# Decayed linear attention gated by a top-4 mixture of experts

A Trainium2 kernel in Tile, and a series of changes to it. Each change is traced through the code, then its result is given.

Python generators emit the work in stages, and `both` interleaves two of them so that independent stages share the engines. `phase_a` normalizes 512 tokens of one batch, computes router logits, attention gates (stored to `sig_d`) and the shared expert; `routing()` then builds the token lists by matmuls over one-hot and sign factors, and `expert_units()` gathers rows, runs the experts and scatters with accumulation into `sum_d`. `attention(b)` runs chunked linear attention in groups of four heads, and `tail(b)` multiplies its projection by the SiLU of the expert sum and adds `x`. Weights and activations are split into a high and a low part so that three matmuls accumulate in a PSUM bank for most products with weights. Pools with a fixed number of slots for each tag hold the tiles, and dependencies taken from the traced order of reads and writes supply all semaphores.

## The inputs

The reference program's inputs, by name, type and shape:

~~~text
L0_attn_x: float32 [8, 512, 512]
L0_attn_Wq: float32 [512, 512]
L0_attn_Wk: float32 [512, 512]
L0_attn_Wv: float32 [512, 512]
L0_attn_Wo: float32 [512, 512]
L0_attn_Wg1: float32 [512, 32]
L0_attn_Wg2: float32 [32, 512]
L0_attn_norm_weight: float32 [512]
L0_ffn_gate_w: float32 [16, 512]
L0_ffn_Wg: float32 [16, 512, 128]
L0_ffn_Wu: float32 [16, 512, 128]
L0_ffn_Wd: float32 [16, 128, 512]
L0_ffn_sWg: float32 [512, 128]
L0_ffn_sWu: float32 [512, 128]
L0_ffn_sWd: float32 [128, 512]
L0_ffn_shared_gate_w: float32 [512, 1]
~~~

## The kernel

This version passes the check below.

~~~python
from contextlib import ExitStack
import numpy as np
import concourse.bass as bass
import concourse.tile as tile
from concourse import mybir
from concourse._compat import with_exitstack
F32 = mybir.dt.float32
F32R = mybir.dt.float32r
F16 = mybir.dt.float16
BF16 = mybir.dt.bfloat16
I32 = mybir.dt.int32
U32 = mybir.dt.uint32
AF = mybir.ActivationFunctionType
ALU = mybir.AluOpType
AX = mybir.AxisListType
P = 128
B, N, D = 8, 512, 512
T = B * N
NT = T // P
H, HD = 16, 32
G, HG = 4, 4
C = 128
NC = N // C
KC = D // P
E, F, TOPK = 16, 128, 4
DW = D + E
RK = HD
LN_EPS, RMS_EPS = 1e-5, 1e-6
BASE = 10000.0
NB = (T * TOPK + E * (P - 1)) // P
NB += NB % 2
NQUAD = (T * TOPK // P - 3 * E) // 4
NPAIR = (T * TOPK // P - E) // 2
NU = NPAIR + NB - 2 * NPAIR
NW = NU - NQUAD
SIZES = (4, 2, 1)
TS = 2 * P
LG0 = 96
NL = E + 1
POOL = (2,)
SHARED, BEFORE, MIDDLE, LAST = (0, 1, 2), (0, 1, 2, 3), (4, 5), (6, 7)
N_ROUTING, N_PAIRS, N_SINGLES, N_LEAD = 28, 37, 40, 14
N_ATT = 4 + NC // 2 + 5 * G - 2
SWAP = [(i + HD // 2) % HD for i in range(HD)]
def shape_constants():
    f = np.float32
    c = {}
    lam = -(f(2.0) ** (f(-8.0) * (np.arange(H, dtype=f) + f(1.0)) / f(H))).astype(f)
    i = np.arange(C, dtype=f)
    diff = i[None, :] - i[:, None]
    dec = np.exp(lam[None, :, None] * np.maximum(diff, f(0.0))[:, None, :])
    c["dmask"] = np.where(diff[:, None, :] >= 0, dec, f(0.0))
    dq = np.exp(lam[:, None] * (i[None, :] + f(1.0)))
    c["dq"] = np.repeat(dq.reshape(G, HG, 1, C), HD, axis=2).reshape(G, P, C).transpose(1, 0, 2)
    c["dk"] = np.exp(lam[None, :] * (f(C) - f(1.0) - i[:, None]))
    lc = np.exp(lam * f(C))
    c["lamc"] = np.repeat(lc.reshape(G, HG, 1), HD, axis=2).reshape(G, P).T
    half = HD // 2
    theta = (f(BASE) ** (f(-2.0) * np.arange(half, dtype=f) / f(HD))).astype(f)
    ang = (np.arange(N, dtype=f)[None, :] * theta[:, None]).astype(f)
    c["cos"] = np.tile(np.cos(ang), (2 * HG, 1))
    c["sin"] = np.tile(np.concatenate([-np.sin(ang), np.sin(ang)], axis=0), (HG, 1))
    c["blk"] = np.kron(np.eye(HG), np.ones((HD, HD)))
    c["ident"] = np.eye(P)
    sel = np.zeros((P, G, 2, H))
    exp = np.zeros((NC, 2, H, G, P))
    for g in range(G):
        for j in range(HG):
            sel[j * HD : (j + 1) * HD, g, :, g * HG + j] = 1.0 / HD
            exp[:, :, g * HG + j, g, j * HD : (j + 1) * HD] = -1.0
    c["sel"], c["exp"] = sel, exp
    c["second"] = np.tile(np.repeat([0.0, 1.0], H), NC)[:, None]
    p = np.arange(P)
    c["before"] = (p[:, None] < p[None, :])
    steps = 0.5 * (np.eye(P) - np.eye(P, k=1))
    steps[P - 1, 0] = 0.5
    c["steps"] = steps
    token = np.arange(NT)[None, :] * P + p[:, None] - T // 2
    c["token"] = token + (token >= 0)
    c["zero"] = np.zeros((P, D))
    c["spill"] = T // 2 + p[:, None]
    c["count"] = np.tile(np.arange(NB)[None, :], (P, 1))
    return {k: np.ascontiguousarray(v.reshape(P, -1), dtype=f) for k, v in c.items()}
@with_exitstack
def tile_block(ctx: ExitStack, tc: tile.TileContext, a: dict, out: bass.AP):
    nc = tc.nc
    PSUM, DRAM = bass.MemoryType.PSUM, bass.MemoryType.DRAM
    x = a["x"]
    def pool(stack, name, bufs=1, **kw):
        return stack.enter_context(tc.tile_pool(name=name, bufs=bufs, **kw))
    def raw(t):
        return t.bitcast(F32)
    const = pool(ctx, "const")
    dram = pool(ctx, "dram", space=DRAM)
    xn_d = dram.tile([T, DW], F32, name="xn_d")
    sum_d = [dram.tile([T + P, D], F32, name=f"sum{u}_d") for u in range(2)]
    sig_d = dram.tile([B, P, G, N], F32, name="sig_d")
    on_d = dram.tile([B, P, G, N], F32, name="on_d")
    def load(name, shape, where=const):
        t = where.tile(shape, F32, tag=name, name=name)
        flat = t if len(shape) == 2 else t.rearrange(
            "p a b -> p (a b)" if len(shape) == 3 else "p a b c -> p (a b c)")
        nc.sync.dma_start(flat, a[name])
        return t
    def split(src, hi, lo, engine=None):
        high = nc.scalar.copy(hi, src)
        (engine or nc.vector).tensor_tensor(lo, src, raw(hi), ALU.subtract)
        return high
    latest = []
    def matmul3(ps, pairs, first=True, last=True):
        terms = [t for (sh, sl), (mh, ml) in pairs for t in ((sh, mh), (sh, ml), (sl, mh))]
        for n, (s, m) in enumerate(terms):
            latest[:] = [nc.tensor.matmul(
                ps, lhsT=s, rhs=m, start=(first and n == 0),
                stop=(last and n == len(terms) - 1))]
    def bank(p, name, tag=None):
        return p.tile([P, 512], F32, tag=tag or p.name, name=name)
    at1 = pool(ctx, "at1")
    at2 = pool(ctx, "at2", bufs=2)
    atp = pool(ctx, "atp", space=PSUM, bufs=2)
    asp = pool(ctx, "asp", space=PSUM, bufs=2)
    pha = ExitStack()
    pas = pool(pha, "pas")
    pab = pool(pha, "pab", space=PSUM, bufs=1)
    phx = ExitStack()
    pax = pool(phx, "pax", bufs=2)
    raws, xs, latest_norm = {}, {}, []
    mhalf = const.tile([P, NC], F32, tag="mhalf", name="mhalf")
    nc.vector.memset(mhalf, -0.5)
    eps_rms = const.tile([P, 1], F32, tag="eps_rms", name="eps_rms")
    nc.vector.memset(eps_rms, RMS_EPS)
    def load_x(b):
        t = pax.tile([P, NC, D], F32, tag="x", name=f"x_{b}")
        for n in range(NC):
            nc.sync.dma_start(t[:, n], x[b, n * P : (n + 1) * P, :])
        return t
    def norm(b):
        xb = raws.pop(b) if b in raws else load_x(b)
        mv = pax.tile([P, NC, 2], F32, tag="mv", name=f"mv_{b}")
        for t in range(NC):
            st = pax.tile([P, 6], F32, tag="st", name=f"st_{b}_{t}")
            nc.vector.bn_stats(st, xb[:, t, :])
            nc.vector.bn_aggr(mv[:, t, :], st)
        rstd = pax.tile([P, NC], F32, tag="rstd", name=f"rstd_{b}")
        nc.vector.tensor_scalar(rstd, mv[:, :, 1], LN_EPS, None, ALU.add)
        nc.gpsimd.tensor_tensor(rstd, rstd, mhalf, ALU.pow)
        for t in range(NC):
            latest_norm[:] = [nc.vector.tensor_scalar(
                xb[:, t, :], xb[:, t, :], mv[:, t, 0:1], rstd[:, t : t + 1],
                ALU.subtract, ALU.mult)]
        nc.sync.dma_start(
            xn_d[b * N : (b + 1) * N, :D].rearrange("(t p) d -> p t d", p=P), xb)
        return xb
    def load_split(src, hi, lo, name, engine=None):
        t = pax.tile([P, D], F32, tag="raw", name=f"{name}_raw", bufs=5)
        nc.sync.dma_start(t, src)
        split(t, hi, lo, engine)
    ident = load("ident", [P, P])
    raws[0] = load_x(0)
    rtg_h = pas.tile([P, KC, P], F32R, tag="rtg_h", name="rtg_h")
    rtg_l = pas.tile([P, KC, P], F32R, tag="rtg_l", name="rtg_l")
    load_split(a["rtg"], rtg_h.rearrange("p k c -> p (k c)"),
               rtg_l.rearrange("p k c -> p (k c)"), "rtg")
    sh_h = pas.tile([P, 3, 512], F32R, tag="sh_h", name="sh_h")
    sh_l = pas.tile([P, 3, 512], F32R, tag="sh_l", name="sh_l")
    xs[0] = norm(0)
    with tc.issue_after(latest_norm[0].ins):
        for n in range(3):
            load_split(a["shared"][:, n * 512 : (n + 1) * 512], sh_h[:, n], sh_l[:, n], f"shr{n}")
    wg2 = pax.tile([P, D], F32, tag="raw", name="wg2_raw", bufs=5)
    nc.sync.dma_start(wg2[: 3 * RK], a["wg2"])
    wg2_s = pas.tile([3 * RK, D], F32R, tag="wg2_s", name="wg2_s")
    nc.scalar.copy(wg2_s, wg2[: 3 * RK])
    lo3 = slice(2 * RK, 3 * RK)
    nc.vector.tensor_tensor(wg2_s[lo3], wg2[lo3], raw(wg2_s)[lo3], ALU.subtract)
    lg = pas.tile([P, NT, NL], F32, tag="lg", name="lg")
    mx = pas.tile([P, NT, 8], F32, tag="mx", name="mx")
    mi = pas.tile([P, NT, 8], U32, tag="mi", name="mi")
    shg = pas.tile([P, NT], F32, tag="shg", name="shg")
    def transposed(src, k, hi, lo, name):
        ps = bank(pab, f"psT_{name}_{k}", "tr")
        for t in range(NC):
            nc.tensor.transpose(
                ps[:, t * P : (t + 1) * P], src[:, t, k * P : (k + 1) * P], ident)
        split(ps, hi, lo)
    shared_xT = {}
    def clear(i0, i1):
        nc.sync.dma_start(
            sum_d[1][i0 * P : i1 * P, :].rearrange("(i p) d -> p i d", p=P),
            a["zero"].unsqueeze(1).to_broadcast([P, i1 - i0, D]))
    def phase_a(b):
        xb = xs.pop(b) if b in xs else norm(b)
        def w(n, k):
            s = slice(k * F, (k + 1) * F)
            return sh_h[:, n, s], sh_l[:, n, s]
        pr, pg, pu = (bank(pab, f"p{n}_{b}", f"p{n}") for n in "rgu")
        if b in SHARED:
            xTh, xTl = (at1.tile([P, KC, N], F32R, tag=f"xT{n}", name=f"xT{n}_{b}") for n in "hl")
        xT = []
        def turn(k):
            if b in SHARED:
                xT.append((xTh[:, k], xTl[:, k]))
            else:
                xT.append([pax.tile([P, N], F32R, tag=f"xT{n}", name=f"xT{n}_a{b}_{k}")
                           for n in "hl"])
            transposed(xb, k, *xT[k], f"a{b}")
        turn(0)
        for k in range(KC):
            matmul3(pr, [((rtg_h[:, k, :], rtg_l[:, k, :]), xT[k])], k == 0, k == KC - 1)
            if k + 1 < KC:
                turn(k + 1)
            for n, ps in enumerate((pg, pu)):
                matmul3(ps, [(w(n, k), xT[k])], k == 0, k == KC - 1)
        if b in SHARED:
            shared_xT[b] = xT
        yield
        lgT = pax.tile([P, N], F32, tag="lgT", name=f"lgT_{b}", bufs=1)
        nc.scalar.copy(lgT[LG0 : LG0 + NL], pr[LG0 : LG0 + NL])
        g1 = pax.tile([3 * RK, N], F32R, tag="g1", name=f"g1_{b}", bufs=1)
        nc.scalar.copy(g1, pr[: 3 * RK])
        lo2 = slice(RK, 2 * RK)
        nc.vector.tensor_tensor(g1[lo2], pr[lo2], raw(g1)[lo2], ALU.subtract)
        hh = pax.tile([P, N], F32R, tag="hh", name=f"shh_{b}", bufs=1)
        hl = pax.tile([P, N], F32R, tag="hl", name=f"shl_{b}", bufs=1)
        h = pax.tile([P, N], F32, tag="s", name=f"ss_{b}", bufs=1)
        nc.scalar.activation(h, pg, AF.Silu)
        nc.vector.tensor_tensor(h, h, pu, ALU.mult)
        split(h, hh, hl)
        pl = bank(pab, f"pl_{b}", "tr")
        for t in range(NC):
            nc.tensor.transpose(
                pl[:, t * 32 : t * 32 + NL], lgT[LG0 : LG0 + NL, t * P : (t + 1) * P],
                ident[LG0 : LG0 + NL, LG0 : LG0 + NL])
        lgb = lg[:, b * NC : (b + 1) * NC, :]
        nc.vector.tensor_copy(
            lgb, pl[:, : NC * 32].rearrange("p (t e) -> p t e", e=32)[:, :, :NL])
        for t in range(b * NC, (b + 1) * NC):
            nc.vector.max(mx[:, t, :], lg[:, t, :E])
            nc.vector.max_index(mi[:, t, :], mx[:, t, :], lg[:, t, :E])
        yield
        sg = shg[:, b * NC : (b + 1) * NC]
        nc.scalar.activation(sg, lgb[:, :, E], AF.Sigmoid)
        for g in range(G):
            sig = pax.tile([P, N], F32, tag="sig", name=f"sig_{b}_{g}")
            pgt = bank(pab, f"pgt_{b}_{g}", "pr")
            nc.tensor.matmul(
                pgt, lhsT=wg2_s[:, g * P : (g + 1) * P], rhs=g1, start=True, stop=True)
            nc.scalar.activation(sig, pgt, AF.Sigmoid)
            nc.sync.dma_start(sig_d[b, :, g, :], sig)
        yield
        for t in range(NC):
            y = pax.tile([P, D], F32, tag="y", name=f"ysh_{b}_{t}")
            ts = slice(t * P, (t + 1) * P)
            py = bank(pab, f"psy_{b}_{t}", "p" + "gu"[t % 2])
            matmul3(py, [((hh[:, ts], hl[:, ts]), (sh_h[:, 2, :], sh_l[:, 2, :]))])
            nc.scalar.activation(y, py, AF.Copy, scale=sg[:, t : t + 1])
            r0 = b * N + t * P
            nc.sync.dma_start(sum_d[0][r0 : r0 + P, :], y)
        if b:
            clear((b - 1) * (NT + 1) // (B - 1), b * (NT + 1) // (B - 1))
        yield
    wqkv = {}
    def load_w(name, engine=nc.gpsimd):
        hi = const.tile([P, KC, D], F32R, tag=f"{name}_h", name=f"{name}_h")
        lo = const.tile([P, KC, D], F32R, tag=f"{name}_l", name=f"{name}_l")
        for k in range(KC):
            load_split(a[name][k * P : (k + 1) * P, :], hi[:, k], lo[:, k], f"{name}{k}",
                       engine)
        wqkv[name] = hi, lo
    tok = const.tile([P, NB], I32, tag="tok", name="tok")
    dest = const.tile([P, NB], I32, tag="dest", name="dest")
    tex = const.tile([1, NW], I32, tag="tex", name="tex")
    texoh = const.tile([P, NW, E], BF16, tag="texoh", name="texoh")
    def routing():
        rp = pool(pha, "rp", reuse_waits="tile")
        mif = rp.tile([P, TOPK, NT], F32, tag="mif", name="mif")
        nc.vector.tensor_copy(mif, mi[:, :, :TOPK].rearrange("p i k -> p k i"))
        oh = rp.tile([P, TOPK, E, NT], F32, tag="oh", name="oh")
        for k in range(TOPK):
            nc.vector.tensor_tensor(
                oh[:, k], mif[:, k].unsqueeze(1).to_broadcast([P, E, NT]),
                count[:, :E].unsqueeze(2).to_broadcast([P, E, NT]), ALU.is_equal)
        zero = rp.tile([P, E * NT], F32, tag="zero", name="zero")
        nc.vector.memset(zero, 0.0)
        chosen = rp.tile([P, E * NT], BF16, tag="chosen", name="chosen")
        c2 = rp.tile([P, 2, E * NT], F32, tag="c2", name="c2")
        ohf = oh.rearrange("p k e i -> p k (e i)")
        nc.vector.tensor_tensor(c2, ohf[:, :2], ohf[:, 2:], ALU.add)
        nc.vector.tensor_tensor(chosen, c2[:, 0], c2[:, 1], ALU.add)
        before_h = rp.tile([P, P], BF16, tag="before_h", name="before_h")
        nc.vector.tensor_copy(before_h, before)
        ones_h = rp.tile([P, P], BF16, tag="ones_h", name="ones_h")
        nc.vector.memset(ones_h, 1.0)
        pw, pt = bank(pab, "r_pw", "pr"), bank(pab, "r_pt", "pg")
        nc.tensor.matmul(pt, lhsT=ones_h, rhs=chosen, start=True, stop=True)
        nc.tensor.matmul(pw, lhsT=before_h, rhs=chosen, start=True, stop=True)
        run = rp.tile([P, E, NT], F32, tag="run", name="run")
        runf = run.rearrange("p e i -> p (e i)")
        nc.vector.tensor_tensor_scan(runf, pt, zero, 0.0, ALU.add, ALU.add)
        upto = run[:, :, NT - 1]
        n_e = rp.tile([P, E], F32, tag="n_e", name="n_e")
        nc.vector.tensor_copy(n_e, upto)
        nc.vector.tensor_tensor(n_e[:, 1:], upto[:, 1:], upto[:, : E - 1], ALU.subtract)
        m_i = rp.tile([P, 4, E], I32, tag="m_i", name="m_i")
        nc.vector.tensor_scalar(m_i[:, 3], n_e, float(P - 1), None, ALU.add)
        nc.vector.tensor_scalar(m_i[:, 3], m_i[:, 3], 7, None, ALU.arith_shift_right)
        nc.vector.tensor_scalar(m_i[:, 2], m_i[:, 3], 1, None, ALU.bitwise_and)
        nc.vector.tensor_scalar(
            m_i[:, 1], m_i[:, 3], 1, 1, ALU.arith_shift_right, ALU.bitwise_and)
        nc.vector.tensor_scalar(m_i[:, 0], m_i[:, 3], 2, None, ALU.arith_shift_right)
        m = rp.tile([P, 3, E], F32, tag="m", name="m")
        nc.vector.tensor_copy(m, m_i[:, :3])
        for n in range(2):
            nc.vector.tensor_scalar(m[:, n], m[:, n], float(SIZES[n]), None, ALU.mult)
        ends = rp.tile([P, 3, E], F32, tag="ends", name="ends")
        nc.vector.tensor_tensor_scan(
            ends.rearrange("p n e -> p (n e)"), m.rearrange("p n e -> p (n e)"),
            zero[:, : 3 * E], 0.0, ALU.add, ALU.add)
        begins = rp.tile([P, 3, E], F32, tag="begins", name="begins")
        nc.vector.tensor_tensor(begins, ends, m, ALU.subtract)
        jump = rp.tile([P, 2, E], F32, tag="jump", name="jump")
        nc.vector.tensor_tensor(jump, begins[:, 1:], ends[:, :2], ALU.subtract)
        nc.vector.tensor_scalar(jump, jump, float(P), None, ALU.mult)
        off = rp.tile([P, E], F32, tag="off", name="off")
        nc.vector.scalar_tensor_tensor(off, begins[:, 0], float(P), upto, ALU.mult, ALU.subtract)
        nc.vector.tensor_tensor(off, off, n_e, ALU.add)
        turn = rp.tile([P, 2, E], F32, tag="turn", name="turn")
        nc.vector.tensor_tensor(turn[:, 0], upto, n_e, ALU.subtract)
        nc.vector.scalar_tensor_tensor(
            turn[:, 0], m[:, 0], float(P), turn[:, 0], ALU.mult, ALU.add)
        nc.vector.scalar_tensor_tensor(
            turn[:, 1], m[:, 1], float(P), turn[:, 0], ALU.mult, ALU.add)
        row = rp.tile([P, E, NT], F32, tag="row", name="row")
        rowf = row.rearrange("p e i -> p (e i)")
        nc.vector.tensor_tensor(rowf, runf, pt, ALU.subtract)
        nc.vector.tensor_tensor(rowf, rowf, pw, ALU.add)
        late = rp.tile([P, 2, E, NT], F32, tag="c2", name="late")
        for n in range(2):
            nc.vector.tensor_tensor(
                late[:, n], row, turn[:, n].unsqueeze(2).to_broadcast([P, E, NT]), ALU.is_ge)
            nc.vector.tensor_tensor(
                late[:, n], late[:, n], jump[:, n].unsqueeze(2).to_broadcast([P, E, NT]),
                ALU.mult)
        nc.vector.tensor_tensor(
            row, row, off.unsqueeze(2).to_broadcast([P, E, NT]), ALU.add)
        for n in range(2):
            nc.vector.tensor_tensor(row, row, late[:, n], ALU.add)
        ohr = rp.tile([P, TOPK, E * NT], F32, tag="ohr", name="ohr")
        for k in range(TOPK):
            nc.vector.tensor_tensor(ohr[:, k], ohf[:, k], rowf, ALU.mult)
        rows = rp.tile([P, TOPK, NT], F32, tag="rows", name="rows")
        nc.vector.tensor_reduce(
            rows, ohr.rearrange("p k (e i) -> p k i e", i=NT), axis=AX.X, op=ALU.add)
        slot = rp.tile([P, TOPK, NT], I32, tag="slot", name="slot")
        nc.vector.tensor_copy(slot, rows)
        def weights_and_tiles():
            v = mx[:, :, :TOPK]
            wk_t = rp.tile([P, TOPK, NT], F32, tag="wk_t", name="wk_t")
            wki = wk_t.rearrange("p k i -> p i k")
            nc.vector.tensor_tensor(
                wki, v, mx[:, :, 0:1].to_broadcast([P, NT, TOPK]), ALU.subtract)
            nc.scalar.activation(wk_t, wk_t, AF.Exp)
            den = rp.tile([P, NT], F32, tag="den", name="den")
            nc.vector.tensor_reduce(den, wki, axis=AX.X, op=ALU.add)
            nc.vector.reciprocal(den, den)
            nc.vector.tensor_tensor(
                wk_t, wk_t, den.unsqueeze(1).to_broadcast([P, TOPK, NT]), ALU.mult)
            comb = rp.tile([P, NT, E], F32, tag="comb", name="comb")
            wsel = rp.tile([P, TOPK, E, NT], F32, tag="ohr", name="wsel")
            for k in range(TOPK):
                nc.vector.tensor_tensor(
                    wsel[:, k], oh[:, k], wk_t[:, k].unsqueeze(1).to_broadcast([P, E, NT]), ALU.mult)
            nc.vector.tensor_reduce(
                comb, wsel.rearrange("p k e i -> p i e k"), axis=AX.X, op=ALU.add)
            nc.sync.dma_start(xn_d[:, D:].rearrange("(i p) e -> p i e", p=P), comb)
            texf = rp.tile([P, NW], F32, tag="texf", name="texf")
            w0, b0 = 0, 0
            for n, size in enumerate(SIZES):
                b1 = (4 * NQUAD, 2 * NPAIR, NB)[n]
                w1 = w0 + (b1 - b0) // size
                nw, ne = w1 - w0, (n + 1) * E
                block = count[:, b0:b1].rearrange("p (w s) -> p w s", s=size)[:, :, 0]
                le = rp.tile([P, nw, ne], F32, tag="ohr", name=f"le{n}")
                nc.vector.tensor_tensor(
                    le, ends[:, : n + 1].rearrange("p n e -> p (n e)").unsqueeze(1)
                    .to_broadcast([P, nw, ne]), block.unsqueeze(2).to_broadcast([P, nw, ne]),
                    ALU.is_le)
                nc.vector.tensor_reduce(texf[:, w0:w1], le, axis=AX.X, op=ALU.add)
                for i in range(n):
                    nc.vector.scalar_tensor_tensor(
                        texf[:, w0:w1], le[:, :, (i + 1) * E - 1], float(-E), texf[:, w0:w1],
                        ALU.mult, ALU.add)
                w0, b0 = w1, b1
            nc.vector.tensor_scalar(texf, texf, float(E - 1), None, ALU.min)
            nc.vector.tensor_copy(tex, texf[0:1])
            nc.vector.tensor_tensor(
                texoh, texf.unsqueeze(2).to_broadcast([P, NW, E]),
                count[:, :E].unsqueeze(1).to_broadcast([P, NW, E]), ALU.is_equal)
        part = rp.tile([P, 2, TOPK * NT], I32, tag="part", name="part")
        slf = slot.rearrange("p k i -> p (k i)")
        nc.vector.tensor_scalar(part[:, 0], slf, 7, None, ALU.arith_shift_right)
        nc.vector.tensor_scalar(part[:, 1], slf, P - 1, None, ALU.bitwise_and)
        pf = rp.tile([P, 2, TOPK * NT], F32, tag="pf", name="pf")
        nc.vector.tensor_copy(pf, part)
        nc.vector.tensor_scalar(pf[:, 1], pf[:, 1], -1.0, 0.5, ALU.mult, ALU.add)
        cnt = rp.tile([P, NB], F16, tag="cnt", name="cnt")
        nc.vector.tensor_copy(cnt, count)
        ptok = bank(pab, "r_tok", "pu")
        factors = {}
        lag = 2
        for i in range(NT + lag):
            if i < NT:
                factors[i] = []
                for k in range(TOPK):
                    col = k * NT + i
                    oa = rp.tile([P, NB], F16, tag="oa", name=f"oa_{i}_{k}", bufs=12)
                    nc.vector.tensor_scalar(
                        oa, cnt, pf[:, 0, col : col + 1], token[:, i : i + 1],
                        ALU.is_equal, ALU.mult)
                    ob = rp.tile([P, P], F16, tag="ob", name=f"ob_{i}_{k}", bufs=12)
                    nc.scalar.activation(
                        ob, count[:, :P], AF.Sign, bias=pf[:, 1, col : col + 1], scale=1.0)
                    factors[i].append((ob, oa))
            if i >= lag:
                with tc.issue_after(latest[-1].ins):
                    for k, (ob, oa) in enumerate(factors.pop(i - lag)):
                        nc.tensor.matmul(
                            ptok[:, :NB], lhsT=ob, rhs=oa, start=(i == lag and k == 0),
                            stop=(i == NT + lag - 1 and k == TOPK - 1))
            yield
            if i == NT // 4:
                weights_and_tiles()
                yield
        tsum = rp.tile([P, NB], F32, tag="tsum", name="tsum")
        nc.vector.tensor_copy(tsum, ptok[:, :NB])
        ptd = bank(pab, "r_tokd", "pr")
        nc.tensor.matmul(ptd[:, :NB], lhsT=steps, rhs=tsum, start=True, stop=True)
        v = rp.tile([P, NB], F32, tag="v", name="v")
        nc.vector.tensor_copy(v, ptd[:, :NB])
        pos = rp.tile([P, NB], F32, tag="pos", name="pos")
        nc.vector.tensor_scalar(pos, v, 0.0, None, ALU.is_gt)
        none = rp.tile([P, NB], F32, tag="none", name="none")
        nc.vector.tensor_scalar(none, v, 0.0, spill, ALU.is_equal, ALU.mult)
        nc.vector.tensor_tensor(v, v, pos, ALU.subtract)
        nc.vector.tensor_scalar(tok, v, float(T // 2), None, ALU.add)
        nc.vector.tensor_tensor(v, v, none, ALU.add)
        nc.vector.tensor_scalar(dest, v, float(T // 2), None, ALU.add)
    normed = {}
    finish = []
    def attention(b):
        if b in SHARED:
            xT = shared_xT.pop(b)
        else:
            xh, xl = (at1.tile([P, KC, N], F32R, tag=f"xT{n}", name=f"xT{n}_{b}") for n in "hl")
            for t in range(NC):
                xb = at2.tile([P, D], F32, tag="sc", name=f"xb_{b}_{t}", bufs=4)
                r0 = b * N + t * P
                nc.sync.dma_start(xb, xn_d[r0 : r0 + P, :D])
                ps = bank(atp, f"psT_b{b}_{t}")
                for k in range(KC):
                    nc.tensor.transpose(
                        ps[:, k * P : (k + 1) * P], xb[:, k * P : (k + 1) * P], ident)
                ts = slice(t * P, (t + 1) * P)
                split(ps.rearrange("p (k t) -> p k t", t=P), xh[:, :, ts], xl[:, :, ts])
            xT = [(xh[:, k], xl[:, k]) for k in range(KC)]
        yield
        if finish:
            finish.pop()()
        def project(n, g):
            wh, wl = wqkv["w" + n]
            gs = slice(g * P, (g + 1) * P)
            pp = bank(atp, f"p{n}_{b}_{g}")
            matmul3(pp, [((wh[:, k, gs], wl[:, k, gs]), xT[k]) for k in range(KC)])
            s = at2.tile([P, N], F32, tag="s", name=f"s{n}_{b}_{g}")
            nc.scalar.activation(s, pp, AF.Silu)
            sw = at2.tile([P, N], F32, tag="sw", name=f"sw{n}_{b}_{g}")
            nc.vector.stream_shuffle(sw, s, SWAP)
            r = at2.tile([P, N], F32, tag=f"{n}T", name=f"{n}T_{b}_{g}")
            nc.gpsimd.tensor_tensor(r, s, cos, ALU.mult)
            (nc.gpsimd if b in POOL else nc.vector).tensor_tensor(sw, sw, sin, ALU.mult)
            (nc.gpsimd if b in POOL else nc.vector).tensor_tensor(r, r, sw, ALU.add)
            return r
        kT = project("k", 0)
        yield
        qT = project("q", 0)
        yield
        on = at1.tile([P, G, N], F32, tag="on", name=f"on_{b}")
        nc.sync.dma_start(on, sig_d[b])
        v = at1.tile([P, NC, D], F32, tag="v", name=f"v_{b}")
        wvh, wvl = wqkv["wv"]
        for t in range(NC):
            ts = slice(t * P, (t + 1) * P)
            pv = bank(atp, f"pv_{b}_{t}")
            matmul3(pv, [((xT[k][0][:, ts], xT[k][1][:, ts]), (wvh[:, k], wvl[:, k]))
                         for k in range(KC)])
            nc.scalar.copy(v[:, t, :], pv)
            if t % 2:
                yield
        for g in range(G):
            gs = slice(g * P, (g + 1) * P)
            sc = []
            def scores(jj):
                pss = [asp.tile([P, NC, C], F32, tag="asp", name=f"ps_{b}_{g}_{jj + j}")
                       for j in range(2)]
                for c in range(NC):
                    cs = slice(c * C, (c + 1) * C)
                    for j in range(2):
                        hs = slice((jj + j) * HD, (jj + j + 1) * HD)
                        nc.tensor.matmul(
                            pss[j][:, c], lhsT=kT[hs, cs], rhs=qT[hs, cs], start=True, stop=True)
                for j in range(2):
                    h = g * HG + jj + j
                    s = at2.tile([P, NC, C], F32, tag="sc", name=f"sc_{b}_{h}", bufs=4)
                    nc.vector.tensor_tensor(
                        s, pss[j], dmask[:, h].unsqueeze(1).to_broadcast([P, NC, C]), ALU.mult)
                    sc.append(s)
            pk = bank(atp, f"pk_{b}_{g}")
            for c in range(NC - 1):
                nc.tensor.transpose(pk[:, c * P : (c + 1) * P], kT[:, c * C : (c + 1) * C], ident)
            kd = at1.tile([P, NC - 1, HG, HD], F32, tag="kd", name=f"kd_{b}_{g}")
            pk4 = pk[:, : (NC - 1) * P].rearrange("p (c h d) -> p c h d", c=NC - 1, d=HD)
            if b in MIDDLE:
                nc.vector.tensor_tensor(
                    kd, pk4, dk[:, g * HG : (g + 1) * HG].unsqueeze(1).unsqueeze(3)
                    .to_broadcast([P, NC - 1, HG, HD]), ALU.mult)
            else:
                for j in range(HG):
                    h = g * HG + j
                    nc.scalar.activation(
                        kd[:, :, j], pk4[:, :, j], AF.Copy, scale=dk[:, h : h + 1])
            qd = at1.tile([P, NC - 1, C], F32, tag="qd", name=f"qd_{b}_{g}")
            nc.gpsimd.tensor_tensor(
                qd, qT[:, C:].rearrange("p (c t) -> p c t", t=C),
                dq[:, g].unsqueeze(1).to_broadcast([P, NC - 1, C]), ALU.mult)
            scores(0)
            yield
            if g + 1 < G:
                kT_next = project("k", g + 1)
                yield
                qT_next = project("q", g + 1)
                yield
            pkv = bank(atp, f"pkv_{b}_{g}")
            for c in range(NC - 1):
                nc.tensor.matmul(
                    pkv[:, c * P : (c + 1) * P], lhsT=kd[:, c].rearrange("p h d -> p (h d)"),
                    rhs=v[:, c, gs], start=True, stop=True)
            st = at1.tile([P, NC - 1, P], F32, tag="st", name=f"st_{b}_{g}")
            nc.vector.tensor_tensor(
                st, pkv[:, : (NC - 1) * P].rearrange("p (c e) -> p c e", e=P),
                blk.unsqueeze(1).to_broadcast([P, NC - 1, P]), ALU.mult)
            for c in range(1, NC - 1):
                nc.vector.scalar_tensor_tensor(
                    st[:, c], st[:, c - 1], lamc[:, g : g + 1], st[:, c], ALU.mult, ALU.add)
            scores(2)
            yield
            po = bank(atp, f"po_{b}_{g}")
            for c in range(NC):
                cs = slice(c * C, (c + 1) * C)
                if c:
                    nc.tensor.matmul(
                        po[:, cs], lhsT=st[:, c - 1], rhs=qd[:, c - 1], start=True, stop=False)
                for j in range(HG):
                    h = g * HG + j
                    nc.tensor.matmul(
                        po[j * HD : (j + 1) * HD, cs], lhsT=v[:, c, h * HD : (h + 1) * HD],
                        rhs=sc[j][:, c], start=(c == 0), stop=True)
            nc.vector.tensor_tensor(on[:, g, :], po, on[:, g, :], ALU.mult)
            yield
            if g + 1 < G:
                kT, qT = kT_next, qT_next
        pm = bank(atp, f"pm_{b}")
        for g in range(G):
            sq = at2.tile([P, N], F32, tag="s", name=f"sq_{b}_{g}")
            nc.scalar.activation(sq, on[:, g, :], AF.Square)
            for c in range(NC):
                nc.tensor.matmul(
                    pm[c * 32 : (c + 1) * 32, :C], lhsT=sel[:, g, :],
                    rhs=sq[:, c * C : (c + 1) * C], start=(g == 0), stop=(g == G - 1))
        rs = at1.tile([P, C], F32, tag="rs", name=f"rs_{b}")
        nc.scalar.activation(rs, pm[:, :C], AF.Sqrt, bias=eps_rms, scale=1.0)
        nc.vector.reciprocal(rs, rs)
        rh = at1.tile([P, C], F32R, tag="rh", name=f"rh_{b}")
        nc.vector.tensor_copy(rh, rs)
        nc.vector.scalar_tensor_tensor(rh, raw(rh), second, rs, ALU.mult, ALU.subtract)
        def end():
            for c in range(NC):
                cs = slice(c * C, (c + 1) * C)
                rows = slice(c * 32, (c + 1) * 32)
                pb = bank(atp, f"pb_{b}_{c}")
                for g in range(G):
                    nc.tensor.matmul(
                        pb[:, g * P : (g + 1) * P], lhsT=exp_r[rows, g, :], rhs=rh[rows, :],
                        start=True, stop=True)
                nc.vector.tensor_tensor(
                    on[:, :, cs], on[:, :, cs], pb.rearrange("p (g t) -> p g t", t=C), ALU.mult)
            if b == B - 1:
                normed[b] = on
            else:
                nc.sync.dma_start(on_d[b], on)
        finish.append(end)
        yield
    def emit(stages, n=None):
        while n is None or n > 0:
            if next(stages, stages) is stages:
                return
            n = None if n is None else n - 1
    def both(*parts):
        at = [0] * len(parts)
        total = sum(n for _, n in parts)
        for i in range(1, total + 1):
            for p, (stages, n) in enumerate(parts):
                while at[p] * total < n * i:
                    at[p] += 1
                    emit(stages, 1)
        for stages, _ in parts:
            emit(stages)
    def first(stages, n):
        for _ in range(n):
            yield next(stages)
    def chain(*parts):
        for p in parts:
            yield from p
    a0, a1 = attention(0), attention(1)
    start = phase_a(0)
    emit(start, 1)
    load_w("wk", nc.vector)
    cos = load("cos", [P, N])
    sin = load("sin", [P, N])
    emit(start, 1)
    emit(a0, 2)
    raws[4] = load_x(4)
    load_w("wq")
    load_w("wv")
    nc.sync.dma_start(sum_d[0][T:, :], a["zero"])
    dk = load("dk", [P, H])
    blk = load("blk", [P, P])
    lamc = load("lamc", [P, G])
    dmask = load("dmask", [P, H, C])
    dq = load("dq", [P, G, C])
    sel = load("sel", [P, G, 2 * H])
    second = load("second", [P, 1])
    count = load("count", [P, NB], pas)
    token = load("token", [P, NT], pas)
    spill = load("spill", [P, 1], pas)
    before = load("before", [P, P], pas)
    steps = load("steps", [P, P], pas)
    exp_t = pax.tile([P, D], F32, tag="raw", name="exp_raw", bufs=5)
    nc.sync.dma_start(exp_t, a["exp"])
    exp_r = const.tile([P, G, P], F32R, tag="exp_r", name="exp_r")
    nc.vector.tensor_copy(exp_r.rearrange("p g q -> p (g q)"), exp_t)
    raws[5] = load_x(5)
    others = chain(*(attention(b) for b in range(2, B)))
    both((chain(start, phase_a(4), phase_a(5)), 10), (a0, 16))
    both((chain(phase_a(1), phase_a(6)), 8), (a0, N_ATT))
    both((chain(phase_a(7), phase_a(3)), 8), (a1, 18))
    both((phase_a(2), 4), (a1, N_ATT))
    phx.close()
    both((routing(), 35), (first(others, N_ROUTING), N_ROUTING))
    pha.close()
    moe = ExitStack()
    mo2 = pool(moe, "mo2", bufs=2, reuse_waits="tile")
    mop = pool(moe, "mop", space=PSUM, bufs=3, reuse_waits="tile")
    weights = []
    tiles = {}
    def load_of(j):
        return j // 2 if j < 2 * NQUAD else j - NQUAD
    def expert_weights(j, name, n0, n1):
        if j and load_of(j) == load_of(j - 1):
            return tiles[j - 1][name]
        shape = [P, n1 - n0, 512]
        w = mo2.tile(shape, F32, tag=f"w{name}", name=f"w{name}_{j}", bufs=n1 - n0)
        with ExitStack() as behind:
            if weights:
                behind.enter_context(tc.issue_after(weights[-1].ins))
            e = nc.sync.value_load(tex[0:1, load_of(j) : load_of(j) + 1], min_val=0, max_val=E - 1)
            weights.append(nc.sync.dma_start(
                w.rearrange("p a b -> p (a b)"),
                a["experts"][bass.ds(e, 1), :, n0 * 512 : n1 * 512]
                .rearrange("o p f -> (o p) f")))
        hi = mo2.tile(shape, F32R, tag=f"h{name}", name=f"h{name}_{j}")
        lo = mo2.tile(shape, F32R, tag=f"l{name}", name=f"l{name}_{j}")
        split(w, hi, lo)
        return hi, lo
    def blocks(j):
        return (2 * j, 2 * j + 1) if j < NPAIR else (NPAIR + j,)
    def expert_rows(j):
        cols = blocks(j)
        n = len(cols)
        xg = mo2.tile([P, n, DW], F32, tag="xg", name=f"xg_{j}", bufs=3)
        for u, col in enumerate(cols):
            nc.gpsimd.indirect_dma_start(
                out=xg[:, u, :], out_offset=None, in_=xn_d[:, :],
                in_offset=bass.IndirectOffsetOnAxis(ap=tok[:, col : col + 1], axis=0))
        we = mo2.tile([P, n, E], F32, tag="we", name=f"we_{j}")
        nc.vector.tensor_tensor(
            we, xg[:, :, D:], texoh[:, load_of(j)].unsqueeze(1).to_broadcast([P, n, E]), ALU.mult)
        wr = mo2.tile([P, n], F32, tag="wr", name=f"wr_{j}", bufs=4)
        nc.vector.tensor_reduce(wr, we, axis=AX.X, op=ALU.add)
        tiles[j] = {"xg": xg, "wr": wr, "gu": expert_weights(j, "gu", 0, 2), "xT": []}
    def expert_transposes(j, k):
        c = tiles[j]
        n = len(blocks(j))
        ps = bank(mop, f"pst_{j}_{k}", "mm")
        for kk in range(4 // n):
            for u in range(n):
                c0 = (kk * n + u) * P
                nc.tensor.transpose(
                    ps[:, c0 : c0 + P], c["xg"][:, u, (k + kk) * P : (k + kk + 1) * P], ident)
        hi = mo2.tile([P, 4 // n, n * P], F32R, tag=f"xh{k}", name=f"xh_{j}_{k}")
        lo = mo2.tile([P, 4 // n, n * P], F32R, tag=f"xl{k}", name=f"xl_{j}_{k}")
        split(ps.rearrange("p (k t) -> p k t", t=n * P), hi, lo)
        c["xT"] += [(hi[:, kk], lo[:, kk]) for kk in range(4 // n)]
    def swiglu(c, j, ps_g, ps_u, width):
        h = mo2.tile([P, width], F32, tag="h", name=f"h_{j}", bufs=1)
        nc.scalar.activation(h, ps_g, AF.Silu)
        nc.vector.tensor_tensor(h, h, ps_u, ALU.mult)
        return h
    def split_h(c, j, h, width):
        hh = mo2.tile([P, width], F32R, tag="hh", name=f"hh_{j}")
        hl = mo2.tile([P, width], F32R, tag="hl", name=f"hl_{j}")
        split(h, hh, hl)
        c["hs"] = hh, hl
    def pair_in(j, n):
        c = tiles[j]
        wh, wl = c["gu"]
        if n == 0:
            c["d"] = expert_weights(j, "d", 2, 3)
            c["pgu"] = mop.tile([P, 512], F32, tag="gu", name=f"pgu_{j}", bufs=1)
        pg, pu = (c["pgu"][:, u * TS : (u + 1) * TS] for u in range(2))
        matmul3((pg, pu)[n],
                [((wh[:, n, k * F : (k + 1) * F], wl[:, n, k * F : (k + 1) * F]), c["xT"][k])
                 for k in range(KC)])
        if n == 1:
            split_h(c, j, swiglu(c, j, pg, pu, TS), TS)
    def single_in(j):
        c = tiles[j]
        wh, wl = c["gu"]
        c["d"] = expert_weights(j, "d", 2, 3)
        pgu = mop.tile([P, 512], F32, tag="gu", name=f"pgu_{j}", bufs=1)
        matmul3(pgu[:, : 2 * F].rearrange("p (n f) -> p n f", f=F),
                [(c["xT"][k], (wh[:, :, k * F : (k + 1) * F], wl[:, :, k * F : (k + 1) * F]))
                 for k in range(KC)])
        c["h"] = swiglu(c, j, pgu[:, :F], pgu[:, F : 2 * F], F)
    def single_turn(j):
        c = tiles[j]
        ps = bank(mop, f"psh_{j}", "mm")
        nc.tensor.transpose(ps[:, :P], c["h"], ident)
        split_h(c, j, ps[:, :P], P)
    def expert_out(j, u):
        c = tiles[j]
        (wh, wl), (hh, hl) = c["d"], c["hs"]
        us = slice(u * P, (u + 1) * P)
        py = mop.tile([P, 512], F32, tag="mm", name=f"py_{j}_{u}")
        matmul3(py, [((hh[:, us], hl[:, us]), (wh[:, 0, :], wl[:, 0, :]))])
        y = mo2.tile([P, D], F32, tag="y", name=f"y_{j}_{u}")
        nc.scalar.activation(y, py, AF.Copy, scale=c["wr"][:, u : u + 1])
        col = blocks(j)[u]
        nc.gpsimd.indirect_dma_start(
            out=sum_d[col % 2][:, :],
            out_offset=bass.IndirectOffsetOnAxis(ap=dest[:, col : col + 1], axis=0),
            in_=y[:, :], in_offset=None, compute_op=ALU.add)
    def expert_units():
        for i in range(NU + 3):
            j, jj = i - 1, i - 2
            if i < NU:
                expert_rows(i)
                expert_transposes(i, 0)
                yield
            if NPAIR <= jj - 1:
                expert_out(jj - 1, 0)
                yield
            if NPAIR <= jj < NU:
                single_turn(jj)
            if 0 <= j < NPAIR:
                pair_in(j, 0)
                yield
            elif NPAIR <= j < NU:
                single_in(j)
                yield
            if i < NPAIR:
                expert_transposes(i, 2)
                yield
            if 0 <= j < NPAIR:
                pair_in(j, 1)
                yield
            if 0 <= jj < NPAIR:
                for u in range(2):
                    expert_out(jj, u)
                    yield
    units = expert_units()
    both((first(others, N_PAIRS), N_PAIRS), (first(units, 6 * NPAIR), 6 * NPAIR))
    both((first(others, N_SINGLES), N_SINGLES), (units, 3 * (NU - NPAIR)))
    moe.close()
    tl1 = pool(ctx, "tl1", reuse_waits="tile")
    tl2 = pool(ctx, "tl2", bufs=2, reuse_waits="tile")
    tlp = pool(ctx, "tlp", space=PSUM, bufs=4, reuse_waits="tile")
    nw = load("nw", [P, G], tl1)
    wo_h = tl1.tile([P, KC, D], F32R, tag="wo_h", name="wo_h")
    wo_l = tl1.tile([P, KC, D], F32R, tag="wo_l", name="wo_l")
    for k in range(KC):
        wo_r = tl2.tile([P, D], F32, tag="wo_r", name=f"wo_r_{k}")
        nc.sync.dma_start(wo_r, a["wo"][k * P : (k + 1) * P, :])
        nc.vector.tensor_scalar(wo_r, wo_r, nw[:, k : k + 1], None, ALU.mult)
        split(wo_r, wo_h[:, k], wo_l[:, k])
    def tail(b):
        oh, ol = [], []
        if b == B - 1:
            last = [at1.tile([P, G, N], F32R, tag=f"xT{n}", name=f"o{n}_{b}") for n in "hl"]
        for g in range(G):
            if b == B - 1:
                o, hi, lo = normed[b][:, g], last[0][:, g], last[1][:, g]
            else:
                o = tl2.tile([P, N], F32, tag="o", name=f"o_{b}_{g}")
                nc.sync.dma_start(o, on_d[b, :, g, :])
                hi = tl1.tile([P, N], F32R, tag=f"oh{g}", name=f"oh_{b}_{g}")
                lo = tl1.tile([P, N], F32R, tag=f"ol{g}", name=f"ol_{b}_{g}")
            high = split(o, hi, lo)
            oh.append(hi)
            ol.append(lo)
        yield
        for t in range(NC):
            i = b * NC + t
            ts = slice(t * P, (t + 1) * P)
            acc = tl2.tile([P, D], F32, tag="acc", name=f"acc_{b}_{t}", bufs=6)
            r0 = b * N + t * P
            nc.sync.dma_start(acc, sum_d[0][r0 : r0 + P, :])
            nc.gpsimd.dma_start(acc, sum_d[1][r0 : r0 + P, :], accum_op=ALU.add)
            xo = tl2.tile([P, D], F32, tag="xo", name=f"xo_{i}")
            nc.sync.dma_start(xo, x[b, ts, :])
            with tc.issue_after(high.ins):
                nc.scalar.activation(acc, acc, AF.Silu)
            pw = bank(tlp, f"pw_{i}")
            matmul3(pw, [((oh[g][:, ts], ol[g][:, ts]), (wo_h[:, g], wo_l[:, g]))
                         for g in range(G)])
            nc.vector.tensor_tensor(acc, acc, pw, ALU.mult)
            nc.vector.tensor_tensor(acc, acc, xo, ALU.add)
            nc.sync.dma_start(out[b, ts, :], acc)
            yield
    emit(others, N_LEAD)
    tails = chain(*(tail(b) for b in range(B - 1)))
    n = (NC + 1) * (B - 1) - NC
    both((others, N_ATT * (B - 2) - N_ROUTING - N_PAIRS - N_SINGLES - N_LEAD),
         (first(tails, n), n))
    emit(tails, 1)
    finish.pop()()
    emit(tails, 1)
    final = tail(B - 1)
    emit(final, 1)
    emit(tails)
    emit(final)
def kernel(
    L0_attn_x, L0_attn_Wq, L0_attn_Wk, L0_attn_Wv, L0_attn_Wo, L0_attn_Wg1, L0_attn_Wg2,
    L0_attn_norm_weight, L0_ffn_gate_w, L0_ffn_Wg, L0_ffn_Wu, L0_ffn_Wd, L0_ffn_sWg, L0_ffn_sWu,
    L0_ffn_sWd, L0_ffn_shared_gate_w,
):
    import concourse.bacc as bacc
    from concourse.bass_utils import run_bass_kernel_spmd
    def arr(v):
        return np.asarray(v)
    def by_rows(w):
        w = arr(w)
        lead = w.shape[:-2]
        w = w.reshape(*lead, KC, P, w.shape[-1])
        return np.moveaxis(w, -3, -2).reshape(*lead, P, -1)
    experts = np.concatenate([by_rows(L0_ffn_Wg), by_rows(L0_ffn_Wu), arr(L0_ffn_Wd)], axis=2)
    shared = np.concatenate([by_rows(L0_ffn_sWg), by_rows(L0_ffn_sWu), arr(L0_ffn_sWd)], axis=1)
    g1 = arr(L0_attn_Wg1)
    rtg = np.concatenate(
        [g1, g1, g1, arr(L0_ffn_gate_w).T, arr(L0_ffn_shared_gate_w),
         np.zeros((D, P - LG0 - NL), g1.dtype)], axis=1)
    given = {
        "x": arr(L0_attn_x), "wq": arr(L0_attn_Wq), "wk": arr(L0_attn_Wk), "wv": arr(L0_attn_Wv),
        "wo": arr(L0_attn_Wo), "wg2": np.concatenate([arr(L0_attn_Wg2)] * 3, axis=0),
        "nw": arr(L0_attn_norm_weight).reshape(G, P).T, "rtg": by_rows(rtg),
        "experts": experts, "shared": shared, **shape_constants(),
    }
    nc = bacc.Bacc("TRN2", target_bir_lowering=False, num_devices=1)
    arrays, aps = {}, {}
    for name, v in given.items():
        v = np.ascontiguousarray(v)
        arrays[f"in_{name}"] = v
        aps[name] = nc.dram_tensor(
            f"in_{name}", v.shape, mybir.dt.from_np(v.dtype), kind="ExternalInput").ap()
    out = nc.dram_tensor("out_0", (B, N, D), F32, kind="ExternalOutput").ap()
    with tile.TileContext(nc) as tc:
        tile_block(tc, aps, out)
    r = run_bass_kernel_spmd(nc, [arrays], core_ids=[0])
    return r.results[0]["out_0"]
~~~

## The check

Each version is built for the chip and then run in the instruction-level simulator with its race detector on. The run must end, and the outputs must be finite and agree with the reference within bounds. A version can fail by a data race (a PSUM bank conflict among them), a semaphore race, a deadlock, NaN or inf, wrong values, a read of memory that it has not written, or a refusal by the build. The simulator fills memory that was never written with NaN and refuses most reads of bytes that still belong to an earlier tile. Tile gives a tile its slot at its first write; tiles of one tag take their slots in the order in which the code first writes them, while other ready work may be reordered; a deadlock over slots is found when the kernel is built.

## Change 1, to the kernel above

~~~diff
--- before.py
+++ after.py
@@ -152,7 +152,7 @@
             xn_d[b * N : (b + 1) * N, :D].rearrange("(t p) d -> p t d", p=P), xb)
         return xb
     def load_split(src, hi, lo, name, engine=None):
-        t = pax.tile([P, D], F32, tag="raw", name=f"{name}_raw", bufs=5)
+        t = pax.tile([P, D], F32, tag="raw", name=f"{name}_raw", bufs=3)
         nc.sync.dma_start(t, src)
         split(t, hi, lo, engine)
     ident = load("ident", [P, P])
@@ -167,7 +167,7 @@
     with tc.issue_after(latest_norm[0].ins):
         for n in range(3):
             load_split(a["shared"][:, n * 512 : (n + 1) * 512], sh_h[:, n], sh_l[:, n], f"shr{n}")
-    wg2 = pax.tile([P, D], F32, tag="raw", name="wg2_raw", bufs=5)
+    wg2 = pax.tile([P, D], F32, tag="raw", name="wg2_raw", bufs=3)
     nc.sync.dma_start(wg2[: 3 * RK], a["wg2"])
     wg2_s = pas.tile([3 * RK, D], F32R, tag="wg2_s", name="wg2_s")
     nc.scalar.copy(wg2_s, wg2[: 3 * RK])
@@ -237,9 +237,9 @@
         for t in range(b * NC, (b + 1) * NC):
             nc.vector.max(mx[:, t, :], lg[:, t, :E])
             nc.vector.max_index(mi[:, t, :], mx[:, t, :], lg[:, t, :E])
-        yield
         sg = shg[:, b * NC : (b + 1) * NC]
         nc.scalar.activation(sg, lgb[:, :, E], AF.Sigmoid)
+        yield
         for g in range(G):
             sig = pax.tile([P, N], F32, tag="sig", name=f"sig_{b}_{g}")
             pgt = bank(pab, f"pgt_{b}_{g}", "pr")
@@ -466,6 +466,8 @@
         yield
         if finish:
             finish.pop()()
+        on = at1.tile([P, G, N], F32, tag="on", name=f"on_{b}")
+        nc.sync.dma_start(on, sig_d[b])
         def project(n, g):
             wh, wl = wqkv["w" + n]
             gs = slice(g * P, (g + 1) * P)
@@ -644,7 +646,7 @@
     spill = load("spill", [P, 1], pas)
     before = load("before", [P, P], pas)
     steps = load("steps", [P, P], pas)
-    exp_t = pax.tile([P, D], F32, tag="raw", name="exp_raw", bufs=5)
+    exp_t = pax.tile([P, D], F32, tag="raw", name="exp_raw", bufs=3)
     nc.sync.dma_start(exp_t, a["exp"])
     exp_r = const.tile([P, G, P], F32R, tag="exp_r", name="exp_r")
     nc.vector.tensor_copy(exp_r.rearrange("p g q -> p (g q)"), exp_t)
~~~

The change reduces the `raw` tag from five buffers to three, moves the `sg` sigmoid ahead of a yield, and adds an earlier `on` allocation and load in `attention`, keeping the later one. Two things are to be checked: whether `phase_a(b)` has written `sig_d[b]` before every load of it in `attention(b)`, and whether each `on` tile gives up the single slot before the next one's first write.

`attention(b)` yields once its input is ready and again after `kT = project("k", 0)`; the new load of `sig_d[b]` stands between these two yields. `phase_a(b)` stores `sig_d[b]` between its second and third yield. The main code calls `emit(start, 1)` twice, which leaves `phase_a(0)` at its second yield, then `emit(a0, 2)`; only the next `both` resumes `start`. For b = 1 to 7, `phase_a(b)` is emitted to its end before `attention(b)` starts.

So the load of `sig_d[0]` is traced before all four stores `nc.sync.dma_start(sig_d[b, :, g, :], sig)`. It has no writer to wait for, and the stores wait for it as an earlier reader. It fetches 128 × 4 × 512 words that nothing has written, which the simulator holds as NaN.

The tag `on` has one slot. The new tile's only accessor is its load, since `on` is rebound before any read, so the slot passes on when that load completes. No output depends on these words, because nothing reads this tile; the check still faults the read.

Verdict: it produces NaN or inf.

Result: the version produced NaN or inf.

~~~text
NonfiniteError: sig_d_63 has 262144 nan elements, 100%
~~~

## Change 2, to the kernel above

~~~diff
--- before.py
+++ after.py
@@ -152,7 +152,7 @@
             xn_d[b * N : (b + 1) * N, :D].rearrange("(t p) d -> p t d", p=P), xb)
         return xb
     def load_split(src, hi, lo, name, engine=None):
-        t = pax.tile([P, D], F32, tag="raw", name=f"{name}_raw", bufs=5)
+        t = pax.tile([P, D], F32, tag="raw", name=f"{name}_raw", bufs=3)
         nc.sync.dma_start(t, src)
         split(t, hi, lo, engine)
     ident = load("ident", [P, P])
@@ -167,7 +167,7 @@
     with tc.issue_after(latest_norm[0].ins):
         for n in range(3):
             load_split(a["shared"][:, n * 512 : (n + 1) * 512], sh_h[:, n], sh_l[:, n], f"shr{n}")
-    wg2 = pax.tile([P, D], F32, tag="raw", name="wg2_raw", bufs=5)
+    wg2 = pax.tile([P, D], F32, tag="raw", name="wg2_raw", bufs=3)
     nc.sync.dma_start(wg2[: 3 * RK], a["wg2"])
     wg2_s = pas.tile([3 * RK, D], F32R, tag="wg2_s", name="wg2_s")
     nc.scalar.copy(wg2_s, wg2[: 3 * RK])
@@ -237,9 +237,9 @@
         for t in range(b * NC, (b + 1) * NC):
             nc.vector.max(mx[:, t, :], lg[:, t, :E])
             nc.vector.max_index(mi[:, t, :], mx[:, t, :], lg[:, t, :E])
-        yield
         sg = shg[:, b * NC : (b + 1) * NC]
         nc.scalar.activation(sg, lgb[:, :, E], AF.Sigmoid)
+        yield
         for g in range(G):
             sig = pax.tile([P, N], F32, tag="sig", name=f"sig_{b}_{g}")
             pgt = bank(pab, f"pgt_{b}_{g}", "pr")
@@ -644,7 +644,7 @@
     spill = load("spill", [P, 1], pas)
     before = load("before", [P, P], pas)
     steps = load("steps", [P, P], pas)
-    exp_t = pax.tile([P, D], F32, tag="raw", name="exp_raw", bufs=5)
+    exp_t = pax.tile([P, D], F32, tag="raw", name="exp_raw", bufs=3)
     nc.sync.dma_start(exp_t, a["exp"])
     exp_r = const.tile([P, G, P], F32R, tag="exp_r", name="exp_r")
     nc.vector.tensor_copy(exp_r.rearrange("p g q -> p (g q)"), exp_t)
~~~

The change reduces the `raw` tag of `pax` from five buffers to three at all its allocations and moves the `sg` sigmoid in `phase_a` ahead of a yield. Two things are to be checked: whether every `raw` tile can get one of three slots without a cycle through `issue_after` or the queues, and whether `lgb` is written before the sigmoid reads it.

Eighteen tiles carry the tag `raw`: one for `rtg`, three for `shared`, one for `wg2`, twelve in `load_w`, and `exp_raw`. All state `bufs=3`, so from the fourth on a load waits for a release. The readers of a tile are copies and subtractions that need its own load and write weights with slots of their own. `issue_after(latest_norm[0].ins)` puts only the vector subtractions of `shared` behind `norm(0)`, which uses `x` and statistics and no `raw` tile. The readers of `rtg` lie outside that block and free a slot for the fourth tile. No reader depends on a later `raw` load, so no cycle closes. `wg2` is loaded and read on 96 partitions alone, so a reused slot exposes no old bytes.

`nc.vector.tensor_copy(` writes all `NL` = 17 columns of `lgb`. The sigmoid reads column `E` = 16 and is traced after it in the same stage, so the scalar engine waits for that copy. The `y` activations read `sg` two yields later, from a slice of `shg` that belongs to this `b` alone.

Verdict: it passes the check.

Result: the version passed the check.

## Change 3, on top of change 2

~~~diff
--- before.py
+++ after.py
@@ -407,13 +407,13 @@
         nc.vector.tensor_copy(cnt, count)
         ptok = bank(pab, "r_tok", "pu")
         factors = {}
-        lag = 2
+        lag = 3
         for i in range(NT + lag):
             if i < NT:
                 factors[i] = []
                 for k in range(TOPK):
                     col = k * NT + i
-                    oa = rp.tile([P, NB], F16, tag="oa", name=f"oa_{i}_{k}", bufs=12)
+                    oa = rp.tile([P, NB], F16, tag="oa", name=f"oa_{i}_{k}", bufs=4 * (lag + 1))
                     nc.vector.tensor_scalar(
                         oa, cnt, pf[:, 0, col : col + 1], token[:, i : i + 1],
                         ALU.is_equal, ALU.mult)
~~~

The change raises `lag` in `routing()` from 2 to 3 and sizes `oa` as `4 * (lag + 1)`, leaving `ob` at twelve buffers. Two things are to be checked: whether the matmuls that free an `ob` slot can run before the `ob` write that waits for it, and whether `routing()`, with one more yield, is emitted to its end before `pha.close()`.

Each trip writes four `ob` tiles, so at i = 3 the write of `ob_3_0` is the thirteenth for twelve slots and waits for `ob_0_0`. The only reader of `ob_0_0` is the matmul with k = 0, traced later in that same trip. This matmul needs `ob_0_0` and `oa_0_0`, already written, the bank `ptok`, and a place behind `latest[-1]`, an attention matmul traced earlier that reads nothing from `rp`. None of these needs `ob_3_0`. The matmul is on the tensor engine and the waiting write on the scalar engine, so the matmul is ready work that may go ahead. It frees the slot, and each later trip repeats this, k by k. `oa` has 16 slots for the four groups that are live.

The loop now has `NT + lag` = 35 trips, and i = 8 yields twice: 36 yields. `both` counts off 35, which stops after trip 33. Its closing `emit(stages)` has no count and runs trip 34, whose last matmul sets `stop`, then the code that writes `tok` and `dest`. `pha.close()` comes after that.

Verdict: it passes the check.

Result: the version passed the check.

## Change 4, on top of change 2

~~~diff
--- before.py
+++ after.py
@@ -237,9 +237,9 @@
         for t in range(b * NC, (b + 1) * NC):
             nc.vector.max(mx[:, t, :], lg[:, t, :E])
             nc.vector.max_index(mi[:, t, :], mx[:, t, :], lg[:, t, :E])
+        yield
         sg = shg[:, b * NC : (b + 1) * NC]
         nc.scalar.activation(sg, lgb[:, :, E], AF.Sigmoid)
-        yield
         for g in range(G):
             sig = pax.tile([P, N], F32, tag="sig", name=f"sig_{b}_{g}")
             pgt = bank(pab, f"pgt_{b}_{g}", "pr")
@@ -644,7 +644,7 @@
     spill = load("spill", [P, 1], pas)
     before = load("before", [P, P], pas)
     steps = load("steps", [P, P], pas)
-    exp_t = pax.tile([P, D], F32, tag="raw", name="exp_raw", bufs=3)
+    exp_t = pax.tile([P, D], F32, tag="raw", name="exp_raw", bufs=5)
     nc.sync.dma_start(exp_t, a["exp"])
     exp_r = const.tile([P, G, P], F32R, tag="exp_r", name="exp_r")
     nc.vector.tensor_copy(exp_r.rearrange("p g q -> p (g q)"), exp_t)
~~~

The change moves the `sg` sigmoid in `phase_a` back behind the yield and gives `exp_raw` `bufs=5`, while the other `raw` tiles keep `bufs=3`. Two things are to be checked: whether the `raw` tag of `pax` admits allocations that state different buffer counts, and whether `sg` is written before the `y` activations of `phase_a` read it as their scale.

In the version it starts from, all eighteen `raw` tiles of `pax` state `bufs=3`. Here the seventeen from `load_split` and `wg2` still do, while `exp_t = pax.tile([P, D], F32, tag="raw", name="exp_raw", bufs=5)` states five. Tiles of one tag in one pool share one set of slots. The size of a slot can follow the largest tile of the tag, but the number of slots is a single property of the tag. When the `exp_t` line is traced, `raw` already stands at three, so the two statements contradict each other. The call is rejected there, while the kernel is still being built and before any scheduling over slots.

At that line `start` stands at its second yield, so the moved sigmoid has not been traced. Its order is sound: `nc.scalar.activation(sg, lgb[:, :, E], AF.Sigmoid)` opens the third stage, after `lgb` is written in the second, and the `y` activations that take `scale=sg[:, t : t + 1]` follow in the fourth. That does not help, because no program leaves the build.

Verdict: the build refuses it.

Result: the version was refused by the build.

~~~text
AssertionError: In a pool, same tags must have the same bufs, align_bytes and offset, but bufs 5 != 3 or align_bytes 32 != 32 or offset None != None for raw
  line 886, in kernel: tile_block(tc, aps, out)
  line 647, in tile_block: exp_t = pax.tile([P, D], F32, tag="raw", name="exp_raw", bufs=5)
~~~
